# A change to a kernel

A Trainium2 kernel in Tile. Each change is traced through the code before it is run; then its result is given, and at the end why.

## The inputs

From the reference program:

~~~python
kernel_name = 'mk_gnn_preln_d1_gnn_r8_e6f850'
def setup_inputs(seed: int=0):
    np.random.seed(seed)
    _w = jnp.asarray
    def _rec_inputs():
        import jax
        import jax.numpy as jnp
        _gk = jax.random.key(seed)
        x = -0.000202 + 1 * jax.random.normal(jax.random.fold_in(_gk, 1), (12500, 128), jnp.float32)
        _s = jax.random.randint(jax.random.fold_in(_gk, 2), (200000,), 0, 12500, jnp.int32)
        _d = jax.random.randint(jax.random.fold_in(_gk, 3), (200000,), 0, 12500, jnp.int32)
        _loop = jnp.arange(12500, dtype=jnp.int32)
        src = jnp.concatenate([_s, _d, _loop])
        dst = jnp.concatenate([_d, _s, _loop])
        _o = jnp.argsort(dst, stable=True)
        src = src[_o]
        dst = dst[_o]
        edge_attr_20 = -8.62073e-06 + 0.999901 * jax.random.normal(jax.random.fold_in(_gk, 12), (412500, 20), jnp.float32)
        edge_weight = jax.random.uniform(jax.random.fold_in(_gk, 13), (412500,), jnp.float32, 0.0, 0.999999)
        return (x, src, dst, edge_attr_20, edge_weight)
    x, src, dst, edge_attr_20, edge_weight = _rec_inputs()
    def _L0_gnn_setup():
        import jax, jax.numpy as jnp
        import numpy as np
        N_ATOMS = 6250
        N_EDGES = 200000
        N_ATOM_BASIS = 128
        N_RBF = 20
        N_FILTERS = 128
        LOG2 = 0.6931471805599453
        def ssp(x):
            return jax.nn.softplus(x) - LOG2
        key = jax.random.key(seed)
        ks = jax.random.split(key, 16)
        x = jax.random.normal(ks[0], (N_ATOMS, N_ATOM_BASIS), dtype=jnp.float32)
        f_ij = jax.random.normal(ks[1], (N_EDGES, N_RBF), dtype=jnp.float32)
        rcut_ij = jax.random.uniform(ks[2], (N_EDGES,), dtype=jnp.float32)
        idx_i = jnp.sort(jax.random.randint(ks[3], (N_EDGES,), 0, N_ATOMS))
        idx_j = jax.random.randint(ks[4], (N_EDGES,), 0, N_ATOMS)
        s = lambda fi: 1.0 / np.sqrt(fi)
        W_in2f = jax.random.normal(ks[5], (N_ATOM_BASIS, N_FILTERS), dtype=jnp.float32) * s(N_ATOM_BASIS)
        W_f1 = jax.random.normal(ks[6], (N_RBF, N_FILTERS), dtype=jnp.float32) * s(N_RBF)
        b_f1 = jnp.zeros((N_FILTERS,), dtype=jnp.float32)
        W_f2 = jax.random.normal(ks[7], (N_FILTERS, N_FILTERS), dtype=jnp.float32) * s(N_FILTERS)
        b_f2 = jnp.zeros((N_FILTERS,), dtype=jnp.float32)
        W_o1 = jax.random.normal(ks[8], (N_FILTERS, N_ATOM_BASIS), dtype=jnp.float32) * s(N_FILTERS)
        b_o1 = jnp.zeros((N_ATOM_BASIS,), dtype=jnp.float32)
        W_o2 = jax.random.normal(ks[9], (N_ATOM_BASIS, N_ATOM_BASIS), dtype=jnp.float32) * s(N_ATOM_BASIS)
        b_o2 = jnp.zeros((N_ATOM_BASIS,), dtype=jnp.float32)
        return {'x': x, 'f_ij': f_ij, 'rcut_ij': rcut_ij, 'idx_i': idx_i, 'idx_j': idx_j, 'W_in2f': W_in2f, 'W_f1': W_f1, 'b_f1': b_f1, 'W_f2': W_f2, 'b_f2': b_f2, 'W_o1': W_o1, 'b_o1': b_o1, 'W_o2': W_o2, 'b_o2': b_o2}
    _L0_gnn_all = _L0_gnn_setup()
    _L0_gnn_in = {k: v for k, v in _L0_gnn_all.items() if k in ('W_in2f', 'W_f1', 'b_f1', 'W_f2', 'b_f2', 'W_o1', 'b_o1', 'W_o2', 'b_o2')}
    del _L0_gnn_all
    return {'x': x, 'src': src, 'dst': dst, 'edge_attr_20': edge_attr_20, 'edge_weight': edge_weight, 'L0_gnn_W_in2f': _L0_gnn_in['W_in2f'], 'L0_gnn_W_f1': _L0_gnn_in['W_f1'], 'L0_gnn_b_f1': _L0_gnn_in['b_f1'], 'L0_gnn_W_f2': _L0_gnn_in['W_f2'], 'L0_gnn_b_f2': _L0_gnn_in['b_f2'], 'L0_gnn_W_o1': _L0_gnn_in['W_o1'], 'L0_gnn_b_o1': _L0_gnn_in['b_o1'], 'L0_gnn_W_o2': _L0_gnn_in['W_o2'], 'L0_gnn_b_o2': _L0_gnn_in['b_o2']}
~~~

## The kernel

This version passes the check below. Parts that the changes do not touch are left out, as marked.

~~~python
from contextlib import ExitStack
import concourse.bass as bass
import concourse.tile as tile
from concourse import mybir
from concourse.ap import dram_disjoint_views
from concourse.masks import make_identity
from concourse._compat import with_exitstack
F32 = mybir.dt.float32
BF16 = mybir.dt.bfloat16
F16 = mybir.dt.float16
I32 = mybir.dt.int32
AF = mybir.ActivationFunctionType
ALU = mybir.AluOpType
PSUM = bass.MemoryType.PSUM
P = 128
TG = 16
CH = 512
NCHUNK = TG * P // CH
QT = CH // P
SEGS = (88, 44, 30, 14, 14, 8, 4)
XK = 300
RW = P + 1
VIEWS = 16
BG = 8
ZR = 8
ZN = 1
WR = 42
PK = 2
HOLD = 16
BACK = 16
UT = 6
BIG = float(1 << 11)
EPS = 1e-5
FIRST = 64
NEAR = 2 * P
def ceil_div(a, b):
    return -(-a // b)
# ... lines 38 to 58 left out
):
    nc = tc.nc
    N, D = x.shape
    NG = f_t.shape[0]
    RBF = w_f1.shape[0]
    NT = NG * TG
    assert D == P and src_t.shape == (P, NT)
    NTILE = ceil_div(N, P)
    SUMT = ceil_div(N + P, P)
    parts = next(n for n in range(3, SUMT + 1) if SUMT % n == 0)
    const = ctx.enter_context(tc.tile_pool(name="const", bufs=1))
    NBLK = NTILE
    NFLAG = 6 * len(SEGS) + 9
    QB = QT * NBLK
    assert sum(SEGS) == NG
    NCH = ceil_div(n_edges, CH)
# ... lines 75 to 84 left out
            def low(m):
                return max(0, int(m - 5 * m ** 0.5)) // ZR * ZR
# ... lines 87 to 93 left out
        def tiles(self, b):
            return self.T + (self.b0 <= b < self.b1)
        def row(self, b):
            return (b * self.T + min(max(b - self.b0, 0), self.b1 - self.b0)) * P
    def sbuf(name, shape, dtype=F32):
        return const.tile(shape, dtype, name=name)
    def spread(t, n):
        return t[:, None, :].to_broadcast([t.shape[0], n, P])
    QN = QT * P
    NQ = ceil_div(N, QN)
    NC = NG * NCHUNK
    NPART = ceil_div(NC, P)
    WP = 3 * WR
# ... lines 107 to 121 left out
    before = sbuf("before", [P, P])
# ... lines 123 to 126 left out
    after = sbuf("after", [P, P], F16)
# ... lines 128 to 139 left out
    ln = ctx.enter_context(tc.tile_pool(name="ln", bufs=2))
    state = ctx.enter_context(tc.tile_pool(name="state", bufs=1))
    early_room = state.tile([P, NTILE * P], F32, name="early_room", tag="agg")
# ... lines 143 to 149 left out
    NP = NC // PK
    heads = [slice(0, FIRST // PK), slice(FIRST // PK, NP)]
    shifts = [sbuf(f"shift{i}", [1, h.stop - h.start], I32) for i, h in enumerate(heads)]
    def early_row(k):
        return early_room[0:1, rows_at + k * NC:rows_at + k * NC + NP]
    first = early_row(0).bitcast(I32)
    base, last_w, strays, kept_in = (early_row(k) for k in range(1, 5))
    def load_x(q):
        n = min(QT, NTILE - q * QT)
        full = min(n, N // P - q * QT)
        xb = ln.tile([P, QT, P], F32, name="xb")
        if full < n:
            nc.vector.memset(xb[:, full:n, :], 0.0)
            nc.sync.dma_start(xb[:N % P, full, :], x[q * QN + full * P:N, :])
        if full:
            nc.sync.dma_start(xb[:, :full, :], x[q * QN:q * QN + full * P, :]
                              .rearrange("(c p) f -> p c f", p=P))
        return xb
    def first_load(i):
        h = heads[i]
        nc.sync.dma_start(first[:, h], dst_c[h.start * PK:h.stop * PK:PK, 0:1]
                          .rearrange("c o -> o c"))
    def bounds(i, engine):
        h = heads[i]
        c0 = h.start
        while c0 < h.stop:
            t = table_of[c0 * PK]
            c1 = next((c for c in range(c0, h.stop) if table_of[c * PK] != t), h.stop)
            engine.memset(base[:, c0:c1], float(tables[t][0]))
            engine.memset(last_w[:, c0:c1], float(tables[t][1] - WR))
            c0 = c1
            yield
    def shift(i):
        h = heads[i]
        nc.vector.tensor_sub(strays[:, h], first[:, h], base[:, h])
        nc.vector.tensor_scalar(kept_in[:, h], strays[:, h], 0.0, None, op0=ALU.max)
        nc.vector.tensor_tensor(kept_in[:, h], kept_in[:, h], last_w[:, h], op=ALU.min)
        nc.vector.tensor_copy(shifts[i], kept_in[:, h])
        nc.vector.tensor_tensor(strays[:, h], strays[:, h], kept_in[:, h], op=ALU.not_equal)
        nc.vector.tensor_reduce(bad[:, NFLAG - 1 - i:NFLAG - i], strays[:, h],
                                axis=mybir.AxisListType.X, op=ALU.max)
    def part_load(k):
        c0, n = parts_c[k]
        nc.sync.dma_start(dc[k][:n, :], dst_c[c0:c0 + n, :])
        nc.sync.dma_start(d0_i[k][:n, :], dst_c[c0:c0 + n:PK, 0:1][:, None, :]
                          .to_broadcast([n // PK, PK, 1]))
    def relative(k):
        n = parts_c[k][1]
        d0 = ln.tile([P, 1], F32, name="d0")
        nc.vector.tensor_copy(d0[:n, :], d0_i[k][:n, :])
        nc.vector.tensor_scalar(rel[:n, k, :], dc[k][:n, :], d0[:n, :], None, op0=ALU.subtract)
    def rel_store(k):
        c0, n = parts_c[k]
        nc.sync.dma_start(rel_d[c0:c0 + n, :], rel[:n, k, :])
    def ranges(psum):
        ends = ln.tile([P, 2, NPART], F32, name="ends", bufs=1)
# ... lines 206 to 214 left out
        worst = ln.tile([P, 1], F32, name="worst_rel", bufs=1)
        nc.vector.tensor_reduce(worst, ends, axis=mybir.AxisListType.XY, op=ALU.max)
        nbad = psum.tile([P, QT, P], F32, name="nbad", tag="acc")[:1, 0, :1]
# ... lines 218 to 256 left out
        nc.vector.scalar_tensor_tensor(after, ident, BIG, after, op0=ALU.mult, op1=ALU.add)
        nc.vector.tensor_scalar(rest_of, after, -1.0, 1.0, op0=ALU.mult, op1=ALU.add)
    def biases(psum):
        nc.vector.tensor_scalar(nbf1, bf1, -1.0, None, op0=ALU.mult)
        b12 = psum.tile([P, QT, P], F32, name="b12", tag="acc")[:, 0, :]
        nc.tensor.matmul(b12, bf1.to_broadcast([P, P]), wf2, start=True, stop=True)
        nc.vector.tensor_add(bf12, b12, bf2)
    def late_loads():
        nc.sync.dma_start(wo1, w_o1)
        nc.sync.dma_start(wo2, w_o2)
        nc.sync.dma_start(bo1, b_o1[:, None])
        nc.sync.dma_start(bo2, b_o2[None, :].to_broadcast([P, P]))
    def late_biases(psum):
        nc.vector.tensor_scalar(nbo1, bo1, -1.0, None, op0=ALU.mult)
        b12 = psum.tile([P, QT, P], F32, name="b12_out", tag="acc")[:, 0, :]
        nc.tensor.matmul(b12, bo1.to_broadcast([P, P]), wo2, start=True, stop=True)
        nc.vector.tensor_add(bo2, b12, bo2)
    early = {}
    quads = []
    def make_h(q, psum):
# ... lines 277 to 282 left out
        st = ln.tile([P, QT, 6], F32, name="st")
        mv = ln.tile([P, QT, 2], F32, name="mv")
# ... lines 285 to 287 left out
        rs = ln.tile([P, QT], F32, name="rs")
# ... lines 289 to 291 left out
        ve = ln.tile([P, QT], F32, name="ve")
        nc.vector.tensor_scalar(ve[:, :n], mv[:, :n, 1], EPS, -0.5, op0=ALU.add, op1=ALU.mult)
        r2 = ln.tile([P, QT], F32, name="r2")
# ... lines 295 to 302 left out
        xps = psum.tile([P, QT, P], F32, name="xps", tag="acc")
        for i in range(n):
            nc.tensor.transpose(xps[:, i, :], xb[:, i, :], ident)
        xT = ln.tile([P, QT, P], F32, name="xT")
        nc.scalar.activation(xT[:, :n, :], xps[:, :n, :], AF.Relu)
        yield
        hps = psum.tile([P, QT, P], F32, name="hps", tag="acc")
        for i in range(n):
            nc.tensor.matmul(hps[:, i, :], xT[:, i, :], win, start=True, stop=True)
        hb = ln.tile([P, QT, 3, P], BF16, name="hb")
# ... lines 313 to 336 left out
    def softplus_parts(a, r, z, bias):
        nc.scalar.activation(a, z, AF.Abs, bias=bias)
        nc.scalar.activation(r, z, AF.Relu, bias=bias)
    def softplus_end(a, r):
        softplus_logs(a)
        nc.vector.tensor_add(r, r, a)
    def softplus_logs(a):
        nc.scalar.activation(a, a, AF.Exp, scale=-1.0)
        nc.scalar.activation(a, a, AF.Ln, bias=half, scale=0.5)
    def x_pieces(t0, n):
        n0 = t0 * P
        full = min(n, N // P - t0)
        rest = N - n0 - full * P if full < n else 0
        pieces = []
        if full:
            pieces.append((P, slice(0, full), slice(n0, n0 + full * P)))
        if rest:
            pieces.append((rest, slice(full, n), slice(n0 + full * P, N)))
        return pieces
    def x_load(xo, pieces):
        for p, cs, rows in pieces:
            nc.sync.dma_start(xo[:p, cs, :], x[rows, :].rearrange("(c p) f -> p c f", p=p))
    def x_bias(xo, pieces, engine=nc.vector, b=bo2):
        for p, cs, rows in pieces:
            xi = xo[:p, cs, :]
            engine.tensor_add(xi, xi, spread(b[:p, :], xi.shape[1]))
    def finish(t0, n, sT, quad, psum, z, xo=None, bank=("v", 3)):
        pieces = x_pieces(t0, n)
        if xo is None:
            xo = quad.tile([P, QT, P], F32, name="xo", bufs=6)
# ... lines 367 to 370 left out
        a_n = quad.tile([P, 2, CH], F32, name="a_out", tag="a", bufs=2)[:, 0, :n * P]
        r_n = quad.tile([P, 2, CH], F32, name="r_out", tag="r", bufs=3)[:, 0, :n * P]
# ... lines 373 to 377 left out
        v = psum.tile([P, QT, P], F32, name="v_out", tag=bank[0], bufs=bank[1])
# ... lines 379 to 387 left out
    def anyway(edge, quad, psum):
        none = edge.tile([P, SUMT // parts * P], F32, name="none", bufs=1)
# ... lines 390 to 393 left out
        with tc.For_i(0, NG, 1) as g:
            f = edge.tile([P, CH], F32, name="f")
# ... lines 396 to 399 left out
            for name, t in (("src", src_t), ("dst", dst_t)):
                e = edge.tile([P, TG], I32, name=name)
                nc.sync.dma_start(e, t[:, bass.ds(g * TG, TG)])
                ends.append(e)
            rcut = edge.tile([P, TG], F32, name="rcut")
            nc.sync.dma_start(rcut, rcut_t[:, bass.ds(g * TG, TG)])
            src = edge.tile([P, TG], F32, name="src_f")
            nc.vector.tensor_copy(src, ends[0])
            a = edge.tile([P, NCHUNK, CH], F32, name="a")
            r = edge.tile([P, NCHUNK, CH], F32, name="r")
            for c in range(NCHUNK):
                z = psum.tile([P, 2, CH], F32, name="z")[:, 0, :]
# ... lines 412 to 415 left out
            count = edge.tile([P, TG], F32, name="count")
            other = edge.tile([P, TG], F32, name="other")
            row = edge.tile([P, TG], I32, name="row")
            for t in range(TG):
                c, i = divmod(t, QT)
                nodes = psum.tile([P, P], F32, name="nodes")
                nc.tensor.transpose(nodes, src[:, t:t + 1].to_broadcast([P, P]), ident)
                same = quad.tile([P, P], F32, name="same")
                nc.vector.tensor_scalar(same, nodes, src[:, t:t + 1], rcut[:, t:t + 1],
                                        op0=ALU.is_equal, op1=ALU.mult)
                mark = quad.tile([P, P], F32, name="mark")
# ... lines 427 to 435 left out
                near = quad.tile([P, 3, P], BF16, name="near")
# ... lines 437 to 439 left out
                v = psum.tile([P, P], F32, name="v", bufs=3)
                nc.tensor.matmul(v, r[:, c, i * P:(i + 1) * P], wf2, start=True, stop=True)
                hg = quad.tile([P, P], F32, name="hg")
                nc.vector.tensor_add(hg, near[:, 1, :], near[:, 2, :])
                nc.vector.tensor_add(hg, hg, near[:, 0, :])
                m = quad.tile([P, P], F32, name="m")
                nc.vector.tensor_add(m, v, bf2)
                nc.vector.tensor_mul(m, m, hg)
                acc = psum.tile([P, P], F32, name="acc")
                nc.tensor.matmul(acc, same, m, start=True, stop=True)
                o = quad.tile([P, P], F32, name="o")
# ... lines 451 to 454 left out
        for t0 in range(0, NTILE, QT):
            n = min(QT, NTILE - t0)
            o = quad.tile([P, QT, P], F32, name="s_out")
            nc.sync.dma_start(o[:, :n, :], sums[t0 * P:(t0 + n) * P, :].rearrange("(c p) f -> p c f", p=P))
            tps = psum.tile([P, QT, P], F32, name="t_out", tag="nodes")
            for i in range(n):
                nc.tensor.transpose(tps[:, i, :], o[:, i, :], ident)
            sT = quad.tile([P, QT, P], F32, name="sT")
            nc.scalar.activation(sT[:, :n, :], tps[:, :n, :], AF.Copy)
            z = psum.tile([P, 2, CH], F32, name="z_out", tag="z")[:, 0, :]
            for _ in finish(t0, n, sT[:, :n, :].rearrange("p c f -> p (c f)"), quad, psum, z):
                pass
    with tc.tile_pool(name="edge", bufs=2) as edge, tc.tile_pool(
        name="quad", bufs=3
    ) as quad, tc.tile_pool(name="psum", bufs=1, space=PSUM) as psum, tc.tile_pool(name="state_ps", bufs=1, space=PSUM) as state_ps:
        NB = 2
        SB = 8
        kept = {}
        free = state_ps.tile([P, CH], F32, name="free")[:, :QB]
        free_v = free.rearrange("p (t b) -> p t b", b=NBLK)
        numbers = state_ps.tile([P, CH], F32, name="numbers")
        count_ps, bo2_ps = numbers[:, :P], numbers[:, P:2 * P]
        def clear(seg):
            todo = []
            def put(b, e, low):
                half = seg.tiles(b) * P // 2
                v = seg.views[VIEWS][seg.row(b):seg.row(e), :].rearrange(
                    "(r c) f -> r (c f)", c=half)
                for q in range(0, 2 * (e - b), P):
                    n = min(P, 2 * (e - b) - q)
                    for r in range(low, half - low, ZN * ZR):
                        w = min(ZN * ZR, half - low - r)
                        todo.append((
                            v[q:q + n, r * RW:(r + w) * RW].rearrange("r (k f) -> r k f", f=ZR * RW),
                            zero[:n, None, :].to_broadcast([n, w // ZR, ZR * RW])))
            full = (NBLK - 1) // BG * BG
            for b, e in ((0, seg.b0), (seg.b0, min(seg.b1, full)), (seg.b1, full)):
                if b < e:
                    put(b, e, seg.low)
            for b in range(full, NBLK):
                low = seg.low if b < NBLK - 1 else seg.low_last
                half = seg.tiles(b) * P // 2
                n = (half - 2 * low) // ZR
                for r in range(2):
                    r0 = seg.row(b) + r * half + low
                    todo.append((seg.views[VIEWS][r0:r0 + n * ZR, :]
                                 .rearrange("(q c) f -> q (c f)", c=ZR), zero[:n, :]))
            return todo
        puts = []
        def behind(inst, k, i):
            if k - BACK >= 0:
                tc.add_manual_dep(inst.ins, puts[(k - BACK) * QT + i],
                                  mybir.DependencyInfo(mybir.DependencyClass.Sync,
                                                       mybir.DependencyReason.DATA),
                                  reason="pace of the scatters")
        class Group:
            def __init__(self, g):
# ... lines 512 to 514 left out
                if g % NB == 0:
                    f = edge.tile([P, NB, CH], F32, name="f")
# ... lines 517 to 520 left out
                if i % SB == 0:
                    w = min(SB, ceil_div(self.seg.c1, NCHUNK) - g) * TG
                    cols = slice(g * TG, g * TG + w)
                    src_i = edge.tile([P, SB * TG], I32, name="src_i")
                    nc.sync.dma_start(src_i[:, :w], src_t[:, cols])
                    rcut = edge.tile([P, SB * TG], F32, name="rcut")
# ... lines 527 to 532 left out
                self.rel = edge.tile([WP, NCHUNK, CH], BF16, name="rel", bufs=4)
# ... lines 534 to 539 left out
            def rows(self, c):
# ... lines 541 to 547 left out
                if not kept.get("starts"):
# ... lines 549 to 555 left out
                    kept["starts"] = list(starts)
                start = kept["starts"].pop(0)
                self.near[c] = edge.tile([WP, P], BF16, name="near", bufs=8)
                nc.sync.dma_start(self.near[c], h3_t[t][bass.ds(start, WR), :]
                                  .rearrange("r (k f) -> (r k) f", f=P))
            def columns(self):
                self.edges()
                self.starts()
            def edges(self):
                if len(self.cols) == 3:
                    w, src_i, _ = self.cols
                    part = edge.tile([P, SB * TG], I32, name="part")
                    nc.vector.tensor_scalar(part[:, :w], src_i[:, :w], 7, None,
                                            op0=ALU.logical_shift_right)
                    blk = edge.tile([P, SB * TG], F32, name="blk")
# ... lines 571 to 573 left out
                    place = edge.tile([P, SB * TG], F32, name="place")
# ... lines 575 to 577 left out
            def starts(self):
                if len(self.cols) == 5:
                    w, blk = self.cols[0], self.cols[3]
                    seg = self.seg
                    row = edge.tile([P, 2, SB * TG], F32, name="row_of")
                    for i in range(2):
                        r = row[:, i, :w]
                        nc.vector.tensor_scalar(r, blk[:, :w], float(i - seg.b0), 0.0,
                                                op0=ALU.add, op1=ALU.max)
                        nc.vector.tensor_scalar(r, r, float(seg.b1 - seg.b0), float(P),
                                                op0=ALU.min, op1=ALU.mult)
                        nc.vector.scalar_tensor_tensor(r, blk[:, :w], float(seg.T * P), r,
                                                       op0=ALU.mult, op1=ALU.add)
                    row_t = row[:, :, :w].rearrange("p i (c t) -> p i c t", t=QT)
                    start = edge.tile([P, SB * TG], F32, name="start")
# ... lines 593 to 596 left out
                    for t, half in ((1, -1.0), (2, 0.0)):
                        nc.vector.tensor_scalar(start_t[:, :, t], start_t[:, :, t], 0.5,
                                                seg.T * P / 2 + half, op0=ALU.mult, op1=ALU.add)
                    nc.vector.tensor_scalar(start_t[:, :, 3], row_t[:, 1, :, 3],
                                            seg.T * P - 1.0, None, op0=ALU.add)
                    self.cols += [start]
                self.start = self.cols[5][:, self.at]
            def hidden(self, c):
                z = psum.tile([P, 2, CH], F32, name="z")
                for k in range(2):
                    rows = slice(32 * (c + k), 32 * (c + k) + RBF)
                    mm = nc.tensor.matmul(z[:, k, :], wf1[rows, :], self.f[rows, :],
                                          start=True, stop=True)
                    if k == 1:
                        behind(mm, self.g * NCHUNK + c - LZ, 3)
                self.pair[c] = z
            def hidden_log(self, c):
                z = self.pair[c]
                a = quad.tile([P, 2, CH], F32, name="a", bufs=2)
                nc.scalar.activation(a, z, AF.Abs, bias=bf1)
                nc.scalar.activation(a, a, AF.Exp, scale=-1.0)
                self.pair[c] = z, a
                nc.scalar.activation(a, a, AF.Ln, bias=half, scale=0.5)
            def half_log(self, k):
                if k == 0:
                    self.half = self.pair[0], quad.tile([P, 2, CH], F32, name="a", bufs=2)
                z, a = (t[:, k, :] for t in self.half)
                nc.scalar.activation(a, z, AF.Abs, bias=bf1)
                softplus_logs(a)
            def half_end(self, k):
                if k == 0:
                    self.pair[0] = quad.tile([P, 2, CH], F32, name="r")
                z, a = (t[:, k, :] for t in self.half)
                nc.vector.scalar_tensor_tensor(self.pair[0][:, k, :], z, nbf1, a,
                                               op0=ALU.max, op1=ALU.add)
            def hidden_end(self, c):
                z, a = self.pair[c]
                r = quad.tile([P, 2, CH], F32, name="r")
                nc.vector.scalar_tensor_tensor(r, z, nbf1, a, op0=ALU.max, op1=ALU.add)
                self.pair[c] = r
            def blocks(self, c):
                inb = quad.tile([P, QT, NBLK], F16, name="inb")
                nc.vector.tensor_tensor(
                    inb, count_ps[:, None, :NBLK].to_broadcast([P, QT, NBLK]),
                    self.blk[:, c * QT:(c + 1) * QT, None].to_broadcast([P, QT, NBLK]),
                    op=ALU.is_equal)
                self.inb[c] = inb.rearrange("p t b -> p (t b)")
            def rank(self, c):
                seg = self.seg
                if c == 0:
                    self.top = edge.tile([P, TG], F32, name="top")
                    self.slot = edge.tile([P, TG], I32, name="slot", bufs=8)
                k = self.g * NCHUNK + c
                if k > seg.c0:
                    self.pass_on()
                if k == seg.cleared and k > seg.c0:
                    used = self.used()
                    self.limit(6 * len(segs), ALU.is_gt, seg.low, used[:, :, :NBLK - 1])
                    self.limit(6 * len(segs) + 1, ALU.is_gt, seg.low_last, used[:, :, NBLK - 1:])
                nc.tensor.matmul(free, after, self.inb[c], start=k == seg.c0, stop=False,
                                 skip_group_check=True)
                kept["inb"] = self.inb[c]
            def rank_end(self, c):
# ... lines 660 to 675 left out
                if c == self.n - 1 or self.g == 0:
                    w = slice(c * QT if self.g == 0 else 0, (c + 1) * QT)
                    top = self.top[:, w]
                    nc.vector.scalar_tensor_tensor(top, top, -BIG,
                                                   turn.rearrange("p c t -> p (c t)")[:, w],
                                                   op0=ALU.add, op1=ALU.mult)
                    nc.vector.tensor_add(top, top, self.start[:, w])
                    nc.vector.tensor_scalar(self.slot[:, w], top, 0.0, float(seg.rows - 1),
                                            op0=ALU.max, op1=ALU.min)
            def pass_on(self):
                nc.tensor.matmul(free, rest_of, kept["inb"], start=False, stop=False,
                                 skip_group_check=True)
            def used(self):
                used = state.tile([1, QT, NBLK], F32, name="used")
                nc.vector.tensor_copy(used.rearrange("p t b -> p (t b)"), free[0:1, :])
                return used
            def limit(self, k, op, bound, used):
                ext = state.tile([1, 1], F32, name="ext")
                nc.vector.tensor_reduce(ext, used, axis=mybir.AxisListType.XY,
                                        op=ALU.max if op == ALU.is_gt else ALU.min)
                nc.vector.tensor_scalar(bad[:, k:k + 1], ext, float(bound), None, op0=op)
            def window(self, c):
                at = quad.tile([WP, CH], BF16, name="at")
                nc.vector.tensor_scalar(at, self.rel[:, c, :], prow[:WP, :], None,
                                        op0=ALU.is_equal)
                self.at_w = at
            def bias(self, c):
                v = psum.tile([P, QT, P], F32, name="v", bufs=3)
                nc.scalar.activation(v, spread(bf12, QT), AF.Copy)
                return v
            def value(self, c, v):
                r = self.pair[c // 2 * 2][:, c % 2, :]
                k = self.g * NCHUNK + c - 1
                for i in range(QT):
                    mm = nc.tensor.matmul(v[:, i, :], r[:, i * P:(i + 1) * P], wf2,
                                          start=False, stop=True, skip_group_check=True)
                    if i == 1:
                        behind(mm, k, k % 2)
                kept["v"] = mm
                return v
            def pick(self, c, at, ps):
                near = self.near.pop(c)
                k = self.g * NCHUNK + c - 2
                for i in range(QT):
                    mm = nc.tensor.matmul(ps[:, i, :], at[:, i * P:(i + 1) * P], near,
                                          start=i == 0, stop=i == QT - 1, skip_group_check=True)
                    if i == 1:
                        behind(mm, k, 2 + k % 2)
            def picked(self, c, ps):
                hg = quad.tile([P, QT, P], F32, name="hg")
                for i in range(QT):
                    j = c * QT + i
                    nc.scalar.activation(hg[:, i, :], ps[:, i, :], AF.Copy,
                                         scale=self.rcut[:, j:j + 1])
                return hg
            def message(self, c, v, hg):
                o = quad.tile([P, QT, RW], F32, name="o", bufs=BACK)
                nc.vector.tensor_copy(o[:, :, P], self.place[:, c * QT:(c + 1) * QT])
                nc.vector.tensor_mul(o[:, :, :P], v, hg)
                self.o[c] = o
            def scatter(self, c, after=None):
                views = self.seg.views
                o = self.o.pop(c)
                for i in range(QT):
                    j = c * QT + i
                    put = nc.gpsimd.indirect_dma_start(
                        out=views[j % VIEWS],
                        out_offset=bass.IndirectOffsetOnAxis(ap=self.slot[:, j:j + 1], axis=0),
                        in_=o[:, i, :],
                        in_offset=None,
                    )
                    puts.append(put.ins.name)
                    if i == 0 and after is not None:
                        tc.add_manual_dep(
                            put.ins, after.ins.name,
                            mybir.DependencyInfo(mybir.DependencyClass.Sync,
                                                 mybir.DependencyReason.DATA),
                            reason="pace of TensorE")
                    if i == 0 and self.g * NCHUNK + c == self.seg.cleared:
                        for name in self.seg.clears:
                            tc.add_manual_dep(
                                put.ins, name,
                                mybir.DependencyInfo(mybir.DependencyClass.Sync,
                                                     mybir.DependencyReason.DATA),
                                reason="cleared slots")
        class Collect:
            def __init__(self, seg):
                self.seg = seg
                self.units = []
                b = 0
                while b < NBLK:
                    T = seg.tiles(b)
                    n = next(n for n in (4, 2, 1) if n == 1 or n * T <= UT and b % n == 0
                             and b + n <= NBLK and seg.tiles(b + n - 1) == T)
                    k = ceil_div(T, UT)
                    cuts = [T * i // k for i in range(k + 1)]
                    self.units += [(b, n, t0, t1 - t0) for t0, t1 in zip(cuts, cuts[1:])]
                    b += n
                self.m, self.to, self.acc, self.done = {}, {}, {}, []
            def load(self, u):
                if u >= len(self.units):
                    return
                b, nb, t0, nt = self.units[u]
                T, r = self.seg.tiles(b), self.seg.row(b)
                m = edge.tile([P, UT, RW], F32, name="m", bufs=7)
                nc.sync.dma_start(
                    m[:, :nb * nt, :].rearrange("p (b t) f -> p b (t f)", b=nb),
                    self.seg.table[r:r + nb * T * P, :]
                    .rearrange("(b p t) f -> p b t f", p=P, t=T)[:, :, t0:t0 + nt, :]
                    .rearrange("p b t f -> p b (t f)"))
                self.m[u] = m
            def compare(self, u, engine=nc.vector):
                _, nb, _, nt = self.units[u]
                n = nb * nt
                to = edge.tile([P, UT, P], F32, name="to", bufs=5)
                m = self.m[u]
                if engine is nc.vector:
                    nc.vector.tensor_tensor(to[:, :n, :],
                                            count_ps[:, None, :].to_broadcast([P, n, P]),
                                            m[:, :n, P:].to_broadcast([P, n, P]),
                                            op=ALU.is_equal)
                else:
                    for j in range(n):
                        engine.tensor_scalar(to[:, j, :], places, m[:, j, P:], None,
                                             op0=ALU.is_equal)
                self.to[u] = to
            def add(self, u):
                b0, nb, t0, nt = self.units[u]
                m, to = self.m.pop(u), self.to.pop(u)
                for j in range(nb * nt):
                    b, t = b0 + j // nt, t0 + j % nt
                    i = b % QT
                    if i == 0 and t == 0:
                        banks = BANKS if "rest" in kept else BANKS[:1]
                        tag, bufs = banks[b // QT % len(banks)]
                        self.acc[b // QT] = psum.tile([P, QT, P], F32, name="acc", tag=tag,
                                                      bufs=bufs)
                    nc.tensor.matmul(self.acc[b // QT][:, i, :], m[:, j, :P], to[:, j, :],
                                     start=t == 0, stop=t == self.seg.tiles(b) - 1)
                    if t == self.seg.tiles(b) - 1 and (i == QT - 1 or b == NBLK - 1):
                        self.done.append(b)
                        owed.append(self)
            def ends(self, u):
                b0, nb, t0, nt = self.units[u]
                b = b0 + nb - 1
                return t0 + nt == self.seg.tiles(b) and (b % QT == QT - 1 or b == NBLK - 1)
            def keep(self):
                for b in self.done:
                    b0 = b // QT * QT
                    acc = self.acc.pop(b // QT)
                    if "agg" not in kept:
                        kept["agg"] = state.tile([P, NBLK, P], F32, name="agg")
                    sums_b = kept["agg"][:, b0:b + 1, :]
                    if self.seg is segs[0]:
                        nc.scalar.activation(sums_b, acc[:, :b + 1 - b0, :], AF.Copy)
                    else:
                        nc.vector.tensor_add(sums_b, sums_b, acc[:, :b + 1 - b0, :])
                self.done = []
        BANKS = [("acc", 1), ("v", 3)]
        groups = {}
        NEXT = table_of.index(1) - 1
        LG, LW, LR, LZ = 12, 6, 6, 4
        DELAY, BEYOND = BACK + 1, 20
        HEAD = (0, 2, 4)
        def of(k):
            return groups[k // NCHUNK], k % NCHUNK
        hgs, ats, vs, bs = {}, {}, {}, {}
        summed = []
        owed = []
        made = {}
        def part(name, upto, make):
            for j in range(made.get(name, -1) + 1, min(upto, NCH - 1) + 1):
                make(*of(j))
                made[name] = j
        def pairs(make):
            return lambda g, c: None if c % 2 else make(g, c)
        def rows(g, c):
            g.rows(c)
        def blocks(g, c):
            if c == 0:
                g.columns()
            g.blocks(c)
        def hidden(g, c):
            g.hidden(c)
        def hidden_log(g, c):
            g.hidden_log(c)
        def hidden_end(g, c):
            g.hidden_end(c)
        def window(g, c):
            g.window(c)
            ats[g.g * NCHUNK + c] = g.at_w
        def group(j):
            if j not in groups and j < NG:
                groups[j] = Group(j)
        def ranks(j):
            if 0 <= j < NCH:
                g, c = of(j)
                g.rank(c)
                yield
                g.rank_end(c)
        tops, ps = [], {}
        waiting = []
        LAG, PACED = 1, 24
        def step(k, units=()):
            def has(j):
                return 0 <= j < NCH
            for j in range(max(groups) + 1, min(k + LG, 2 * k + 8) // NCHUNK + 1):
                group(j)
            part("rows", min(k + LW, 2 * k + 5, NEXT if k < NEXT - 3 else NCH), rows)
            for c, u in units:
                c.load(u + AHEAD)
            def message(k):
                g, c = of(k)
                g.message(c, vs.pop(k), hgs.pop(k))
                waiting.append(k)
                scatter(k)
            def scatter(k, after=None):
                while waiting and (waiting[0] < PACED or k >= NCH - PACED // 2
                                   or after is not None and waiting[0] <= k - LAG):
                    j = waiting.pop(0)
                    g, c = of(j)
                    g.scatter(c, after if j >= PACED and k < NCH - PACED // 2 else None)
            if k in vs:
                message(k)
            if not k:
                next(h[1])
            for r in tops:
                for _ in r:
                    pass
            tops.clear()
            def keep():
                for c in owed:
                    c.keep()
                owed.clear()
            if k < NCH or not units:
                keep()
            if has(k + 1):
                g, c = of(k + 1)
                hgs[k + 1] = g.picked(c, ps.pop(k + 1))
                if k + 1 not in vs:
                    vs[k + 1] = g.value(c, bs.pop(k + 1))
                    scatter(k, kept["v"])
            if k in HEAD:
                part("log", k + LZ - 1, pairs(hidden_log))
            if has(k + 2):
                g, c = of(k + 2)
                if k + 2 not in ps:
                    ps[k + 2] = psum.tile([P, QT, P], F32, name="picked", tag="v", bufs=3)
                g.pick(c, ats.pop(k + 2), ps[k + 2])
                if k + 2 > 0:
                    bs[k + 2] = g.bias(c)
            part("window", k + 3, window)
            if k not in HEAD:
                part("end", min(k + LZ - 2, made.get("log", -1)), pairs(hidden_end))
            part("blocks", min(k + LR + 1, 2 * k + 3), blocks)
            for c, u in units:
                c.compare(u)
                keep()
            if 0 <= k < HEAD[-1]:
                message(k + 1)
            upto = max(made["rank"], min(k + LR, 2 * k + 3))
            ready = [ranks(j) for j in range(made["rank"] + 1, upto + 1)]
# ... lines 938 to 941 left out
            for r in ready[-1:]:
                next(r, None)
                tops.append(r)
            if k in HEAD:
                part("end", made["log"] - 1, pairs(hidden_end))
            elif k != -1:
                part("log", min(k + LZ - 1, made["hidden"]), pairs(hidden_log))
            if k not in HEAD[:-1]:
                part("hidden", k + LZ, pairs(hidden))
            for c, u in units:
                if summed:
                    summed[0].add(summed[1])
                summed[:] = c, u
        zeros = {}
        units = {}
        collects = [Collect(seg) for seg in segs]
        AHEAD = 3
        clears = [(seg, d) for seg in segs for d in clear(seg)]
        due = [seg.cleared - 20 if seg is segs[0] else seg.c0 - 10 for seg in segs]
        todo = [sum(seg is s for s, _ in clears) for seg in segs]
        t0, i = 8, 0
        while i < len(segs):
            j = max(range(i, len(segs)), key=lambda j: sum(todo[i:j + 1]) / (due[j] - t0))
            n = sum(todo[i:j + 1])
            for m in range(n):
                zeros.setdefault(t0 + m * (due[j] - t0) // n, []).append(clears.pop(0))
            t0, i = due[j], j + 1
        at = [min(seg.c1 + DELAY, NCH) for seg in segs[:-1]]
        work = [sum(seg.tiles(b) for b in range(NBLK)) for seg in segs[:-1]]
        end = NCH + BEYOND
        rate = {}
        while len(rate) < len(at):
            n = len(at) - len(rate)
            j = max(range(n), key=lambda j: sum(work[j:n]) / (end - at[j]))
            for i in range(j, n):
# ... lines 977 to 980 left out
        for i, c in enumerate(collects[:-1]):
            for u, (_, nb, _, nt) in enumerate(c.units):
                pos = max(pos, at[i])
                todo.append((int(pos), c, u))
                pos += nb * nt / rate[i]
        i, k = 0, todo[0][0]
        units[k] = [todo[0][1:]]
        while i < len(todo):
            k += 1
            while i < len(todo) and todo[i][0] < k:
                if i + 1 < len(todo):
                    units.setdefault(k, []).append(todo[i + 1][1:])
                else:
                    units.setdefault(k, [])
                i += 1
                if todo[i - 1][1].ends(todo[i - 1][2]):
                    break
        def x_ahead(homes, engine, b):
            pending = []
            for q, xo in homes:
# ... lines 1001 to 1003 left out
                xs[q] = xo
                pending.append((xo, pieces))
                yield
                yield
                if len(pending) > 2:
                    x_bias(*pending.pop(0), engine, b)
            for w in pending:
                yield
                x_bias(*w, engine, b)
        def as_quad(t):
            return t.rearrange("p (c f) -> p c f", f=P)
        xs = {}
        NX = 8
        def early_homes():
            for q in range(NX):
                if q < 6:
                    yield q, ln.tile([P, QT, P], F32, name="xo", tag=("xb", "xT", "left")[q // 2],
                                     bufs=2)
                else:
                    t = ln.tile([P, QT, 3, P], BF16, name="xo", tag="hb", bufs=2)
                    yield q, as_quad(t.rearrange("p c k f -> p (c k f)")[:, :2 * CH].bitcast(F32))
        def late_homes():
            for q in range(NX, NX + 12, 2):
                if q < NX + 8:
                    t = edge.tile([P, NCHUNK, CH], BF16, name="xr", tag="rel", bufs=4)
                    t = t.rearrange("p c e -> p (c e)").bitcast(F32)
                else:
                    t = edge.tile([P, NB, CH], F32, name="xf", tag="f")
# ... lines 1032 to 1034 left out
            for q in range(NX + 12, NX + 14):
                yield q, quad.tile([P, QT, P], F32, name="xh", tag="hg")
            for q in range(NX + 14, NQ):
                t = quad.tile([P, QT, RW], F32, name="xm", tag="o", bufs=BACK)
# ... lines 1039 to 1057 left out
        def side():
            others = rest()
            for i in range(1000):
                if i % 9 == 0 and 2 + i // 9 < NQ:
                    quads.append(make_h(2 + i // 9, psum))
                for m in list(quads):
                    if next(m, 1):
                        quads.remove(m)
                if i >= 5 and next(others, 1) and not quads and 2 + i // 9 >= NQ:
                    return
                yield
        with tc.manual_schedule():
# ... lines 1070 to 1096 left out
            part("window", 0, window)
            vs[0] = groups[0].value(0, bs.pop(0))
            next(ready, None)
            made["rank"] = 0
# ... lines 1101 to 1105 left out
            x_late = x_ahead(late_homes(), nc.gpsimd, bo2)
            for k in range(-3, max(NCH, max(units) + 1)):
                for seg, d in zeros.get(k, ()):
                    seg.clears.append(nc.sync.dma_start(*d).ins.name)
                now = units.get(k, ())
                for c, u in now:
                    if u == 0:
                        for i in range(AHEAD):
                            c.load(i)
                if k == NCH:
                    kept["rest"] = True
                step(k, now)
                if k >= 0:
                    for m in h:
                        next(m, None)
                if k > NEXT - 3:
                    next(aside, None)
                if k >= XK:
                    next(x_early, None)
            summed[0].add(summed[1])
            for c in owed:
                c.keep()
            owed.clear()
            worst = state.tile([1, 1], F32, name="worst")
            nc.vector.tensor_reduce(worst, bad, axis=mybir.AxisListType.X, op=ALU.max)
            nc.vector.tensor_copy(flag, worst)
# ... lines 1132 to 1136 left out
            z = psum.tile([P, 2, CH], F32, name="z_out", tag="z")
            outs = []
            for q in range(NQ):
                n = min(QT, NTILE - q * QT)
                sT = kept["agg"][:, q * QT:q * QT + n, :].rearrange("p c f -> p (c f)")
                outs.append(finish(q * QT, n, sT, quad, psum, z[:, q % 2, :], xs[q]))
            def stages(q):
                for d in (1, 2, 3, 4, 5):
                    if 0 <= q - d < NQ:
                        next(outs[q - d], None)
            for u in range(5):
                last.load(u)
            last.compare(0)
            last.compare(1)
            q = 0
            for u in range(len(last.units)):
                last.load(u + 5)
                if u + 2 < len(last.units):
                    last.compare(u + 2, nc.gpsimd if u > 6 and u % 2 else nc.vector)
                done = last.done
                last.done = []
                last.add(u)
                if done:
                    now, last.done = last.done, done
                    last.keep()
                    last.done = now
                    stages(q)
                    q += 1
            last.keep()
            owed.clear()
            for q in range(q, NQ + 5):
                stages(q)
    missed = nc.values_load(flag[0:1, 0:1], min_val=0, max_val=P)
    with tc.If(missed > 0):
        with tc.tile_pool(name="any_e", bufs=2) as edge, tc.tile_pool(
            name="any_q", bufs=2
        ) as quad, tc.tile_pool(name="any_ps", bufs=1, space=PSUM) as psum:
            anyway(edge, quad, psum)
_WEIGHTS = ["W_in2f", "W_f1", "b_f1", "W_f2", "b_f2", "W_o1", "b_o1", "W_o2", "b_o2"]
def kernel(**inputs):
# ... lines 1177 to 1181 left out
    n_edges, n_rbf = edge_attr.shape
    size = TG * P
    pad = -n_edges % size
    def padded(a, spread=0):
        more = np.arange(pad, dtype=a.dtype) * spread % x.shape[0]
        return np.concatenate([np.asarray(a), more.astype(a.dtype)])
    def by_partition(a):
        return np.ascontiguousarray(a.reshape(-1, P).T)
# ... lines 1190 to 1203 left out
    args = [
        nc.dram_tensor(f"in_{k}", a.shape, mybir.dt.from_np(a.dtype), kind="ExternalInput").ap()
        for k, a in arrays.items()
    ]
    args.append(nc.dram_tensor("out_0", x.shape, F32, kind="ExternalOutput").ap())
# ... lines 1209 to 1213 left out
~~~

## The check

Each version is built for the chip and then run in the instruction-level simulator with its race detector on. The run must end, and the outputs must be finite and agree with the reference within bounds. A version can fail by a data race, a semaphore race, a deadlock, NaN or inf, wrong values, a read of memory that it has not written, or a refusal by the build. The simulator fills memory that was never written with NaN and refuses most reads of bytes that still belong to an earlier tile. Tile gives a tile its slot at its first write; tiles of one tag take their slots in the order in which the code first writes them, while other ready work may be reordered; a deadlock over slots is found when the kernel is built. The race detector takes semaphore waits and drains, with what follows from them, as order. Queue order serves between TensorE's matmuls and transposes, except in the row-tile case below; on another engine it does not order a compute instruction's write after an earlier compute instruction's read, whatever the distance. It also counts as data races, when nothing orders them, two engines on one PSUM bank and 32-partition quadrant, reads included; two matmuls from different row tiles of one tiling mode into one bank and quadrant; and two Pool instructions in which different Q7 cores both read or both write the same 16 partitions, the cores being counted from each operand's start partition. A wait on an engine's compute instruction covers its earlier compute instructions. Most reads of SBUF or PSUM bytes last written under another tensor's name are refused, padding included.

## Change 1, to the kernel above

~~~diff
--- before.py
+++ after.py
@@ -645,7 +645,7 @@
                 seg = self.seg
                 if c == 0:
                     self.top = edge.tile([P, TG], F32, name="top")
-                    self.slot = edge.tile([P, TG], I32, name="slot", bufs=8)
+                    self.slot = edge.tile([P, TG], I32, name="slot", bufs=7)
                 k = self.g * NCHUNK + c
                 if k > seg.c0:
                     self.pass_on()
@@ -777,7 +777,7 @@
                     return
                 b, nb, t0, nt = self.units[u]
                 T, r = self.seg.tiles(b), self.seg.row(b)
-                m = edge.tile([P, UT, RW], F32, name="m", bufs=7)
+                m = edge.tile([P, UT, RW], F32, name="m", bufs=8)
                 nc.sync.dma_start(
                     m[:, :nb * nt, :].rearrange("p (b t) f -> p b (t f)", b=nb),
                     self.seg.table[r:r + nb * T * P, :]
@@ -895,6 +895,9 @@
                     j = waiting.pop(0)
                     g, c = of(j)
                     g.scatter(c, after if j >= PACED and k < NCH - PACED // 2 else None)
+            if k < NCH:
+                for c, u in units:
+                    c.compare(u)
             if k in vs:
                 message(k)
             if not k:
@@ -928,7 +931,7 @@
             if k not in HEAD:
                 part("end", min(k + LZ - 2, made.get("log", -1)), pairs(hidden_end))
             part("blocks", min(k + LR + 1, 2 * k + 3), blocks)
-            for c, u in units:
+            for c, u in units if k >= NCH else ():
                 c.compare(u)
                 keep()
             if 0 <= k < HEAD[-1]:
@@ -949,9 +952,12 @@
             if k not in HEAD[:-1]:
                 part("hidden", k + LZ, pairs(hidden))
             for c, u in units:
-                if summed:
-                    summed[0].add(summed[1])
-                summed[:] = c, u
+                summed.append((c, u))
+                while len(summed) > (2 if k < NCH - 1 else 1):
+                    c, u = summed.pop(0)
+                    if k < NCH:
+                        keep()
+                    c.add(u)
         zeros = {}
         units = {}
         collects = [Collect(seg) for seg in segs]
@@ -1122,7 +1128,8 @@
                     next(aside, None)
                 if k >= XK:
                     next(x_early, None)
-            summed[0].add(summed[1])
+            for c, u in summed:
+                c.add(u)
             for c in owed:
                 c.keep()
             owed.clear()
~~~

### Trace

1. The hunks, in order.
- Hunk 1: tag `slot` (I32 `[P, TG]`, pool `edge`) goes from 8 buffers to 7.
- Hunk 2: tag `m` (`[P, UT, RW]` F32, pool `edge`) goes from 7 to 8.
- Hunk 3: for `k < NCH`, `c.compare(u)` moves ahead of `message(k)`. It reads `m` and `count_ps` and writes `to` (`bufs=5`).
- Hunk 4: the old compare loop and its `keep()` run only for `k >= NCH`.
- Hunk 5: `summed` becomes a queue of depth 2 (depth 1 from `k = NCH - 1`), with `keep()` before each `add` for `k < NCH`. This touches `m`, `to`, PSUM tags `acc` (1 slot) and `v` (3 slots), and `agg`.
- Hunk 6: the tail adds everything left in `summed`.

2. Constants. With 412500 edges, `NCH = ceil(412500/512) = 806`. `NG = 202 = sum(SEGS)`, `NBLK = 98`. Segments end near chunks 352, 528, 648, 704, 760, 792, 806. Parts of `rate` and of the segment class are left out, so the number of units per step cannot be formed.

3. SBUF space. One `m` slot is 6 × 129 × 4 = 3096 B per partition, and one `slot` slot is 16 × 4 = 64 B. The net growth is about 3032 B, slightly more with padding. The kernel is tight: `x` quads are housed in borrowed tags, `early_room` shares `agg` at 98 × 512 = 50176 B, and `o` alone is 16 × 2064 = 33024 B. Many tiles sit in left-out lines, so the total cannot be formed. A refusal for space stays possible and is not shown.

4. Does `slot` with 7 buffers deadlock? For a full group g after the first, the slot is first written in `rank_end`, at `c == self.n - 1`, for chunk 4g+3. Ranks run to `k + LR = k + 6`, and the last one is finished through `tops` one step later, so the write comes near step 4g−3 to 4g−2. The last reader is the scatter of chunk 4g+3, released by `waiting[0] <= k - LAG`, near step 4g+4. For g = 50 the write is near step 198 and the last read is issued near step 204. Group 57, which takes the same slot, writes near step 226. About two slots are live in program order, and every reader of a slot is issued well before the write that reuses it. At the start `min(k + LR, 2 * k + 3)` keeps the lead smaller still. No cycle arises.

5. Live `m` tiles for `k < NCH`. Take a step with units u..u+n−1. At the top, `c.load(u + AHEAD)` loads up to u+n+2. The units not yet added are the two in `summed`, u−2 and u−1. Live tiles run from u−2 to u+n+2, which is n+5. The old code held u−1..u+n+2, or n+4, in 7 slots and built, so n ≤ 3 wherever the lookahead is full. Now n+5 ≤ 8 holds for the same n, and the added slot matches the added depth exactly.

6. Segment change. `if u == 0: for i in range(AHEAD): c.load(i)` and the step then load new units 0..3, while `load` returns early past the old segment's end. With new unit 0 alone in the step, the live set is 2 old units plus 4 new, 6 tiles. With an old unit in the same step it is 7. In every case it is the old count plus one, against one more slot.

7. Live `to` tiles, 5 slots. For `k < NCH` a step compares n units while two wait in `summed`, giving n+2. For n = 3 that is 5, which fits exactly. Could n exceed 3 at a segment's tail, where loads return early and step 5 gives no bound? The grouping loop breaks on `ends(...)` of each unit it passes, about one PSUM quad per step. With `UT = 6` and small T, `nb` is 2 or 4, so a quad is few units. For the first segment T is about 352 × 4 / 98 ≈ 14 or more, giving 3 or more units per block, but these are spread by `rate` over many steps. n ≥ 4 before chunk 806 is not shown by the printed lines.

8. The single `acc` slot. Before `"rest"` is set, `banks = BANKS[:1]`, so quad q+1's first matmul needs `keep` of quad q issued earlier. In hunk 5 each pop runs `keep()` and then `c.add(u)`. Say the add of unit A ends quad q and appends to `owed`. The next pop, in the same step or a later one, first runs `keep()`, which reads `acc` into `agg`, and then opens the new tile. This holds for all `k < NCH`, and it also closes the case where two pops in one step cross a quad, which the longer queue now allows. At `k = 805` the depth drops to 1 with two pops for one unit, and each pop is preceded by `keep()`. The reader is a Vector add or a ScalarE copy, and Tile orders it against TensorE on that tile.

9. Steps `k >= NCH`. `summed` enters step 806 with one entry if step 805 had units. In that case compare, `keep()`, append and pop match the old `summed[:] = c, u` order. If step 805 had no units, two entries carry over, and the first later step with units pops one extra with no `keep()` between. The banks then alternate by `b // QT % 2` between `acc` and `v`. Two quads in a row of one segment, both opened from step 806 on, never both need `acc`. The break on `ends` limits a step's pops to about two quad ends, and the next step's `keep()` after `compare` frees them before quad q+2 opens. An unfinished quad opened on `acc` before 806 may be followed by an even quad that wants `acc` again. That needs the `keep` between, which the one-step lag supplies when both are not popped together. This is a residual risk, and only when step 805 is empty.

10. The moved `compare`. It reads `m[u]`, loaded three units earlier or in the `u == 0` preload, which comes before `step`. `self.m[u]` therefore exists and its DMA is a tracked dependency. `count_ps` is read by Vector as its one PSUM input, with an unchanged instruction form. Its new neighbours on Vector are the previous step's last ops and the `tensor_copy` of `message`. It has only one SBUF input, so the two-quadrant hang rule in the Trainium skill page "VectorE: DVE Perf Modes" does not apply. It waits on a `to` slot freed by TensorE adds issued in earlier steps, which do not depend on this step's messages.

11. The removed `keep()` of hunk 4. It is replaced by `if k < NCH or not units: keep()` and by the pop-time call. The order of adds and keeps per collect is unchanged, so `segs[0]` still copies into `agg` before later segments add. When an old segment's last quad is in `owed`, it is kept before the next segment's quad 0 opens. The loop rebinding `c, u` inside `while` is harmless, since the `for` reassigns them.

12. The tail. `for c, u in summed: c.add(u)` adds the one remaining unit, then `owed` is kept. Every unit is appended once and added once, so the sums match the old ones.

13. Weighing. No fault is certain from the printed lines. The possible faults, in the order they would be met, are a space refusal from about 3 KiB more SBUF, then a slot deadlock on `to` if a step before 806 carries four units. The riskiest new access is the opening matmul into the single `acc` slot two units late, closed by `if k < NCH: keep()` before `c.add(u)`. The forecast is that the version passes.

Verdict before the run: it passes the check (chance of passing: 64 in 100).

### Result

The version deadlocked.

~~~text
DeadlockException: Deadlock detected!
Tile m_40961 (needed by I-40962, InstDMACopy from kernel.py::781) is waiting for a slot of tag 'm' (without tag= or offset=, a tile's tag is its name) of pool 'edge' (bufs=8); all of that tag's slots are held by m_40717, m_40772, m_40774, m_40843, m_40902, m_40955, m_40957, m_40959.
Tile to_40969 (needed by I-40970, InstTensorTensor from kernel.py::793) is waiting for a slot of tag 'to' (without tag= or offset=, a tile's tag is its name) of pool 'edge' (bufs=5); all of that tag's slots are held by to_40845, to_40904, to_40963, to_40965, to_40967.
Tile v_41001 (needed by I-41002, InstActivation from kernel.py::704) is waiting for a slot of tag 'v' (without tag= or offset=, a tile's tag is its name) of pool 'psum' (bufs=3); all of that tag's slots are held by picked_40996, v_40877, v_40936.
If the tiles on a line above must be live at the same time, raise bufs= for their tag or give some of them another tag.
  line 1216, in kernel: with tile.TileContext(nc) as tc:
~~~

## Trying a fix

Step 7 found this fault. Four compares (`to_40963` to `to_40969`) follow two queued units (`to_40845`, `to_40904`): six `to` in 5. Step 5's n + 5 likewise gives nine `m` in 8. `v_41001` waits for `message(k)`, queued on Vector behind the blocked compare.

~~~diff
--- before.py
+++ after.py
@@ -883,4 +883,12 @@
                 group(j)
             part("rows", min(k + LW, 2 * k + 5, NEXT if k < NEXT - 3 else NCH), rows)
+            def keep():
+                for c in owed:
+                    c.keep()
+                owed.clear()
+            while summed and len(summed) + len(units) > 5:
+                keep()
+                c, u = summed.pop(0)
+                c.add(u)
             for c, u in units:
                 c.load(u + AHEAD)
@@ -907,8 +915,4 @@
                     pass
             tops.clear()
-            def keep():
-                for c in owed:
-                    c.keep()
-                owed.clear()
             if k < NCH or not units:
                 keep()
~~~

With four units the oldest queued add now precedes loads and compares, so `to` needs 1 + 4 = 5 slots and `m` needs 1 + 3 + 4 = 8. Each early add follows `keep()`, which protects the single `acc` slot, and reads a compare from an earlier step. No SBUF is added. Remaining risks are a deadlock elsewhere that this one hid, and the bank order after step 806. Chance of passing: 77 in 100.

The patched version passed the check.

The run confirms that starting the oldest add before the loads and compares removes the deadlock, and that space suffices; the patched version was not run on a chip. It does not show that nine `m` tiles would deadlock alone. "Step 7 found this fault" says too much: that step named the `to` limit but left four units "not shown". The patch cures the fault and gives up the second queued unit's delay in crowded steps.

## Why change 1 failed

The message shows slots that never come free. The rule behind it is that a wait for a slot must not sit ahead, in engine order, of the work that leads to the slot's release. Here the compare blocks Vector, while the `c.add(u)` that frees its `to` slot stands at the end of the step, on TensorE behind matmuls that need later Vector work. The message does not name that link. Candidates are the `rank` matmuls into `free`, which follow `rank_end` (partly left out), and in even steps the `hidden` matmuls, whose single `z` slot `hidden_end` frees.

Before the change only one unit waited in `summed`, so a step with n units needed n + 1 `to` tiles, which 5 slots hold for n = 4. The `m` excess of that time, n + 4 = 8 tiles in 7 slots, could wait for the first `add` at the end of the step, that of unit u−1, because only the Sync queue stood behind the load. Moving `def keep()` up only makes the early call possible.

On a chip. The build stops while the instructions are being ordered, so no program exists and nothing reaches a chip.

The trace in hindsight. Step 5 went wrong: "The old code held u−1..u+n+2, or n+4, in 7 slots and built, so n ≤ 3". The count was right and the inference was not: `units` is unchanged, so the old code also met a step of four units and still built, which shows that an excess load can wait for the `add` at the end of the step. Step 7 leaned on that bound, found "5, which fits exactly", and closed with "n ≥ 4 before chunk 806 is not shown", an absence rather than a closing line. Step 10 was false for this step: it said that the moved compare waits on a `to` slot freed by adds "issued in earlier steps", but the fourth compare needs an add issued at the end of its own step. The old `to` count was never set against the constant, and a full quad with `nb` = 1 has at least four units before `ends` breaks the loop. Step 13 named this deadlock yet ranked it as merely possible. The space refusal and step 9's `acc` risk did not stop the patched version.

To carry over. When a change deepens a software queue so that a consumer runs later, add the new depth to the live count of every tag that consumer frees, and take the largest per-step batch from the schedule itself. An old `bufs` bounds that batch only where an excess tile could not have waited for a release later in the same step. A tag whose `bufs` was not raised and now fits with zero margin is the first suspect.
